# Top-k context gating of channels, then cross-attention and routed low-rank layers

A Trainium2 kernel in raw Bass, and a series of changes to it. Each change is traced through the code, then its result is given.

`phase_channels` walks eight batches in steps, with each engine running its own queue and semaphores carrying every order between queues. In step b TensorE transposes the normalised rows `xn` into `x_ps` and sums them with `sum_x`, while it already sums and transposes the context rows of batch b + 1. VectorE steers a threshold per context position towards the 154 largest keys, proves the count, falls back to an exact search in `settle`, and forms the masked maxima of older batches. ScalarE copies PSUM to SBUF, counts keys and writes `xn` for the next batch in `normalise`, and GpSimd does squares, powers and folded sums. There is one `xn` pair for all batches, and VectorE numbers its own dependent operations through `link` and the semaphore `chain`.

## The inputs

The reference program's inputs, by name, type and shape:

~~~text
x: float32 [8, 256, 1024]
ctx_4096: float32 [8, 256, 1024]
L0_xattn_conv_w: float32 [1, 2, 7]
L0_xattn_bn_gamma: float32 [1]
L0_xattn_bn_beta: float32 [1]
L0_ffn_A: float32 [8, 16, 1024]
L0_ffn_B: float32 [8, 1024, 16]
L0_ffn_Wr: float32 [8, 1024]
L0_ffn_br: float32 [8]
L1_ffn_W_base: float32 [1024, 1024]
L1_ffn_b_base: float32 [1024]
L1_ffn_W_router: float32 [8, 1024]
L1_ffn_A_stack: float32 [8, 16, 1024]
L1_ffn_B_stack: float32 [8, 1024, 16]
~~~

## The kernel

This version passes the check below. Parts that the changes do not touch are left out, as marked.

~~~python
from contextlib import ExitStack
import concourse.bass as bass
from concourse import mybir
ALU = mybir.AluOpType
ACT = mybir.ActivationFunctionType
AX_X = mybir.AxisListType.X
F32 = mybir.dt.float32
F16 = mybir.dt.float16
BF16 = mybir.dt.bfloat16
P = 128
B = 8
C = 256
D = 1024
CH = C // P
DC = D // P
NT = B * CH
HALF = 512
TOP = 154
TAPS = 7
H = 8
R = 16
HR = H * R
WA = HR + H
EPS_LN = 1e-5
EPS_BN = 1e-5
WS = 64.0
LORA = 2.0
KS = 1.0 / 256.0
WINDOW = 8
AIM = 149.6
QUANTILE, DENSITY = 0.213, 0.39
NEAR_ENOUGH = 13.0
FOLDS = 4
LINKS_A_ROUND = 70
TAKEN = -3.4028234663852886e38
# ... lines 36 to 40 left out
def after(tile):
    pair, slot = tile
    return (pair, 1) if slot == 0 else (pair + 1, 0)
def count(tile):
    return tile[0] + 1
def build_kernel(nc, x, ctx_in, conv_w, bn_gamma, bn_beta, A0, B0, Wr0, br0, W_base, b_base, Wr1, A1, B1, out):
    stack = ExitStack()
    with stack:
        def sb(name, shape, dt=F32, scope=stack):
            return scope.enter_context(nc.sbuf_tensor(name, shape, dt))
        def ps(name, shape, scope, dt=F32):
            return scope.enter_context(nc.psum_tensor(name, shape, dt))
        def sem(name):
            return stack.enter_context(nc.semaphore(name))
        def sems(name, n=2):
            return [sem(f"{name}{i}") for i in range(n)]
        base_hi = sb("base_hi", [P, DC, D], F16)
        base_lo = sb("base_lo", [P, DC, D], F16)
        down_hi = [sb(f"down_hi{i}", [P, DC, WA], F16) for i in range(2)]
        down_lo = [sb(f"down_lo{i}", [P, DC, WA], F16) for i in range(2)]
        up_hi = [sb(f"up_hi{i}", [P, D], F16) for i in range(2)]
        up_lo = [sb(f"up_lo{i}", [P, D], F16) for i in range(2)]
        ident = sb("ident", [P, P])
        ones = sb("ones", [P, P])
        minus_half = sb("minus_half", [P, 2])
        br_bc = sb("br_bc", [P, H])
        bias_bc = sb("bias_bc", [P, D])
        const_ready = sem("const_ready")
        small_in = sem("small_in")
        shared = sb("shared", [P, 4 * CH * 2 * D], F16)
        mask = shared[:, :].bitcast(BF16).rearrange("p (b l c) -> p b l c", b=B, l=DC)
        mean_x = sb("mean_x", [P, NT])
        rstd_x = sb("rstd_x", [P, NT])
        coef = sb("coef", [P, 2, B * DC])
        dcoef = sb("dcoef", [P, B * DC])
        phase_channels(nc, sb, ps, sem, sems, locals())
        resid = sb("resid", [P, NT, D])
        phase_apply(nc, sb, ps, sem, sems, locals())
        phase_stream(nc, sb, ps, sem, sems, locals())
def phase_channels(nc, sb, ps, sem, sems, env):
    x, ctx_in, W_base = env["x"], env["ctx_in"], env["W_base"]
    ident, ones, minus_half = env["ident"], env["ones"], env["minus_half"]
    mask, mean_x, rstd_x, coef, dcoef = (env[k] for k in ("mask", "mean_x", "rstd_x", "coef", "dcoef"))
    const_ready, small_in = env["const_ready"], env["small_in"]
    scope = ExitStack()
    with scope:
        x_in = [[sb(f"x_in{j}{h}", [P, D], F32, scope) for h in range(CH)] for j in range(2)]
        c_in = [[sb(f"c_in{j}{h}", [P, D], F32, scope) for h in range(CH)] for j in range(2)]
        c_sq = [sb(f"c_sq{h}", [P, D], BF16, scope) for h in range(CH)]
        xn = [sb(f"xn{h}", [P, D], F32, scope) for h in range(CH)]
        ones16 = sb("ones16", [P, 1], BF16, scope)
        xt = [sb(f"xt{j}", [P, DC, C], F32, scope) for j in range(2)]
        keys = [sb(f"keys{j}", [P, DC, C], F32, scope) for j in range(2)]
        shut = [sb(f"shut{u}", [P, C], F32, scope) for u in range(DC)]
        cruc = sb("cruc", [P, DC, C], F32, scope)
        w_in = [cruc[:, 4 * s:4 * s + 4, :].rearrange("p u c -> p (u c)") for s in range(2)]
        compared = [sb(f"compared{j}", [P, DC, C], BF16, scope) for j in range(2)]
        taken = sb("taken", [P, DC, C], BF16, scope)
        largest = sb("largest", [P, 2, DC], F32, scope)
        part_sums = sb("part_sums", [P, B * DC, C >> FOLDS], F32, scope)
        top8 = sb("top8", [P, 8], F32, scope)
        work = sb("work", [P, C], F32, scope)
        near = sb("near", [P, DC, 8], F32, scope)
        pick = sb("pick", [P, DC, 8], F32, scope)
        order = sb("order", [P, 1, 8], F32, scope)
        rank = sb("rank", [P, DC], F32, scope)
        level = sb("level", [P, DC], F32, scope)
        last_key = sb("last_key", [P, DC], F32, scope)
        reached = sb("reached", [P, DC], F32, scope)
        wrong = sb("wrong", [P, DC], F32, scope)
# ... lines 111 to 161 left out
        def into_down(i, c0, c1):
            d = {"hi": down_hi[i], "lo": down_lo[i]}
            return lambda part, half: d[part][:, 4 * half:4 * half + 4, c0:c1]
        def into_up(i):
            d = {"hi": up_hi[i], "lo": up_lo[i]}
            return lambda part, half: d[part][:, half * HALF:(half + 1) * HALF].rearrange("p (c n) -> p c n", c=4)
# ... lines 168 to 173 left out
        for n, item in enumerate(items):
            per_slot[n % 2] += 16 * (DC if item[4] == "up" else 1)
            arrived.append(per_slot[n % 2])
        def steps(eng, step, links=None):
            for b in (0, 1):
                step(0, b, b, True, True)
# ... lines 180 to 193 left out
        def before(g, j):
            return (g, 0) if j == 1 else (g - 1, 1)
        def next_to(g, j):
            return (g, 1) if j == 0 else (g + 1, 0)
        block = scope.enter_context(nc.Block())
        @block.sync
        def _(sp):
            sp.dma_start(taps[:, :], env["conv_w"].rearrange("a c t -> (a c t)").partition_broadcast(P)).then_inc(taps_in, 16)
            sp.dma_start(env["br_bc"][:, :], env["br0"].partition_broadcast(P)).then_inc(small_in, 16)
            sp.dma_start(env["bias_bc"][:, :], env["b_base"].partition_broadcast(P)).then_inc(small_in, 16)
            sp.dma_start(bn[:, 0:1], env["bn_gamma"].partition_broadcast(P)).then_inc(small_in, 16)
            sp.dma_start(bn[:, 1:2], env["bn_beta"].partition_broadcast(P)).then_inc(small_in, 16)
            def load_weights(n):
                src, rows, _, _, kind = items[n]
                s = n % 2
                sp.wait_ge(w_turned[s], n // 2)
                if kind == "up":
                    for c in range(DC):
                        sp.dma_start(w_in[s][:, c * P:(c + 1) * P].rearrange("p (h r) -> p h r", h=H),
                                     src[:, c]).then_inc(w_loaded[s], 16)
                else:
                    sp.dma_start(w_in[s][0:rows, :], src).then_inc(w_loaded[s], 16)
            def load(b, j, first=False):
                for h in range(CH):
                    if not first:
                        sp.wait_ge(c_turned, 4 * b - 4)
                    sp.dma_start(c_in[j][h][:, :], ctx_in[b, h * P:(h + 1) * P, :]).then_inc(c_loaded[j][h], 16)
                for h in range(CH):
                    if not first:
                        sp.wait_ge(x_normed, CH * b - CH)
                    sp.dma_start(x_in[j][h][:, :], x[b, h * P:(h + 1) * P, :]).then_inc(x_loaded[j][h], 16)
            for n in range(2):
                load_weights(n)
            load(1, 1, True)
            for n in range(2, len(items)):
                load_weights(n)
            with sp.Fori(1, B // 2) as g:
                for j in range(2):
                    load(2 * g + j, j)
        @block.scalar
        def _(act):
            for h in range(CH):
                act.dma_start(c_in[0][h][:, :], ctx_in[0, h * P:(h + 1) * P, :]).then_inc(c_loaded[0][h], 16)
                act.dma_start(x_in[0][h][:, :], x[0, h * P:(h + 1) * P, :]).then_inc(x_loaded[0][h], 16)
            def hi_parts(n):
                _, _, cols, dest, _ = items[n]
                s = n % 2
                act.wait_ge(w_turned[s], n // 2 + 1)
                for half in range(2):
                    src = w_ps[:, half * HALF:(half + 1) * HALF].rearrange("p (c n) -> p c n", c=4)[:, :, 0:cols]
                    last = act.activation(dest("hi", half), src, ACT.Copy, scale=WS)
                last.then_inc(w_hi, 1)
            def count(g, j, i, behind=2, here=False):
                act.wait_ge(aimed[j], 5 * g + i + 1)
                for u in range(DC):
# ... lines 249 to 256 left out
                    act.activation(keys[j][:, 2 * n:2 * n + 2, :],
                                   c_ps[:, (n % 2) * HALF:(n % 2 + 1) * HALF].rearrange("p (u c) -> p u c", u=2),
                                   ACT.Copy, scale=KS).then_inc(keys_copied, 1)
            def copy_x(b, j):
                for n in range(4):
                    act.wait_ge(x_turned, 4 * b + n + 1)
                    act.activation(xt[j][:, 2 * n:2 * n + 2, :],
                                   x_ps[:, (n % 2) * HALF:(n % 2 + 1) * HALF].rearrange("p (u c) -> p u c", u=2),
                                   ACT.Copy).then_inc(xt_copied, 1)
            def normalise(b, j):
                act.wait_ge(x_shift, 3 * b + 3)
                act.wait_ge(x_turned, 4 * b)
                for h in range(CH):
                    act.activation(xn[h][:, :], x_in[j][h][:, :], ACT.Identity, bias=shift[:, h:h + 1],
                                   scale=rs[:, h:h + 1]).then_inc(x_normed, 1)
            def step(g, j, behind, here, ahead):
                b = 2 * g + j
                old = behind >= 1 and (here or j == 0)
                if here:
                    act.wait_ge(keys_copied, 4 * b + 4)
                    count(g, j, 0, behind, here)
                if old:
                    count(*before(g, j), 4)
                if here:
                    count(g, j, 1, behind, here)
                    if behind >= 2:
                        act.wait_ge(split, b - 1)
                    copy_x(b, j)
                    count(g, j, 2, behind, here)
                if ahead:
                    normalise(b + 1, (j + 1) % 2)
                if here:
                    count(g, j, 3, behind, here)
                if old:
                    act.wait_ge(proven, b)
                    act.dma_start(mask[:, b - 1, :, :], taken[:, :, :]).then_inc(mask_stored, 16)
                if ahead:
                    copy_keys(b + 1, (j + 1) % 2)
# ... lines 295 to 301 left out
        def _(pool):
# ... lines 303 to 316 left out
            def square(g, j):
                for h in range(CH):
                    wait_alone(pool, const_ready, (c_loaded[j][h], 16 * g + 16), (moments, 2 * g + j))
                    pool.tensor_tensor(c_sq[h][:, :], c_in[j][h][:, :], c_in[j][h][:, :], ALU.mult).then_inc(squared, 1)
            def root(b, j):
                wait_alone(pool, const_ready, (spread, b + 1))
                pool.tensor_tensor(sd[j][:, :], v1[j][:, :], half_power[:, :], ALU.pow).then_inc(rooted, 1)
            def scale_and_shift(b):
                wait_alone(pool, const_ready, (x_stats, b + 1))
                pool.tensor_scalar(ve[:, :], mv[:, :, 1], EPS_LN, None, ALU.add).then_inc(x_eps, 1)
                wait_alone(pool, const_ready, (x_eps, b + 1), (x_normed, CH * b))
                pool.tensor_tensor(rs[:, :], ve[:, :], minus_half[:, :], ALU.pow).then_inc(x_rstd, 1)
                pool.tensor_scalar(minus_mean[:, :], mv[:, :, 0], -1.0, None, ALU.mult).then_inc(x_rstd, 1)
                wait_alone(pool, const_ready, (x_rstd, 2 * b + 2))
                pool.tensor_tensor(shift[:, :], minus_mean[:, :], rs[:, :], ALU.mult).then_inc(x_shift, 1)
                pool.tensor_copy(rstd_x[:, bass.ts(b, CH)], rs[:, :]).then_inc(x_shift, 1)
                pool.tensor_copy(mean_x[:, bass.ts(b, CH)], mv[:, :, 0]).then_inc(x_shift, 1)
            def gather(b):
                wait_alone(pool, const_ready, (split, b + 1))
                pool.tensor_copy(maps[:, 0, 0, b, 1:1 + DC], largest[:, 0, :]).then_inc(mapped, 1)
                pool.tensor_copy(maps[:, 1, 0, b, 1:1 + DC], largest[:, 1, :]).then_inc(mapped, 1)
                width = C // 2
                for n in range(FOLDS - 1):
                    pool.tensor_tensor(cruc[:, :, 0:width], cruc[:, :, 0:width], cruc[:, :, width:2 * width],
                                       ALU.add).then_inc(folded, 1)
                    width //= 2
                    wait_alone(pool, const_ready, (folded, (FOLDS - 1) * b + n + 1))
                pool.tensor_tensor(part_sums[:, bass.ts(b, DC), :], cruc[:, :, 0:width], cruc[:, :, width:2 * width],
                                   ALU.add).then_inc(mapped, 1)
            def step(g, j, behind, here, ahead):
                b = 2 * g + j
                if ahead:
                    square(*next_to(g, j))
                    scale_and_shift(b + 1)
                    root(b + 1, (j + 1) % 2)
                if behind >= 2:
                    gather(b - 2)
            square(0, 0)
            scale_and_shift(0)
            root(0, 0)
            pool.wait_ge(mapped, 1)
            steps(pool, step)
            pool.wait_ge(z_var, 1)
            pool.tensor_tensor(zr[:, :], zv[:, :], minus_half[:, :], ALU.pow).then_inc(z_rstd, 1)
        @block.tensor
        def _(pe):
            pe.wait_ge(const_ready, 16)
            def turn_weights(n):
                _, rows, cols, _, _ = items[n]
                s = n % 2
                pe.wait_ge(w_loaded[s], arrived[n])
                pe.wait_ge(w_split, n)
                for c in range(DC):
                    last = pe.transpose(w_ps[:, c * P:c * P + cols], w_in[s][0:rows, c * P:(c + 1) * P],
                                        ident[0:rows, 0:rows])
                last.then_inc(w_turned[s], 1)
            def turn(b, n, dst, src, turned, copied, first=False):
# ... lines 374 to 379 left out
                last.then_inc(turned, 1)
            def turn_x(b, groups, first=False):
                pe.wait_ge(x_normed, CH * b + CH)
                for n in groups:
                    turn(b, n, x_ps, xn, x_turned, xt_copied, first)
            def turn_keys(g, j, groups, first=False):
                for h in range(CH):
                    pe.wait_ge(c_loaded[j][h], 16 * g + 16)
                for n in groups:
                    turn(2 * g + j, n, c_ps, c_in[j], c_turned, keys_copied, first)
            def sum_keys(b, j, first=False):
                pe.wait_ge(squared, CH * b + CH)
                if not first:
                    pe.wait_ge(spread, b - 1)
                for c in range(DC):
                    for h in range(CH):
                        pe.matmul(mom_ps[j][:, 0, c:c + 1], c_in[j][h][:, c * P:(c + 1) * P], ones[:, 0:1],
                                  start=(h == 0), stop=(h == CH - 1))
                    for h in range(CH):
                        last = pe.matmul(mom_ps[j][:, 1, c:c + 1], c_sq[h][:, c * P:(c + 1) * P], ones16[:, :],
                                         start=(h == 0), stop=(h == CH - 1))
                last.then_inc(moments, 1)
            def sum_x(b):
                for c in range(DC):
                    for h in range(CH):
                        last = pe.matmul(sum_ps[:, bass.ds(DC * b + c, 1)], xn[h][:, c * P:(c + 1) * P], ones[:, 0:1],
                                         start=(h == 0), stop=(h == CH - 1))
                last.then_inc(x_summed, 1)
            def step(g, j, behind, here, ahead):
                b = 2 * g + j
                weights = range(4 * b, min(4 * b + 4, len(items))) if behind < 2 else ()
                for n in weights[0:1]:
                    turn_weights(n)
                if here:
                    turn_x(b, (0, 1), behind == 0)
                for n in weights[1:2]:
                    turn_weights(n)
                if ahead:
                    sum_keys(b + 1, (j + 1) % 2, behind == 0)
                if here:
                    sum_x(b)
                    turn_x(b, (2, 3))
                for n in weights[2:3]:
                    turn_weights(n)
                if ahead:
                    turn_keys(*next_to(g, j), (0, 1))
                for n in weights[3:4]:
                    turn_weights(n)
                if behind >= 1 and (here or j == 0):
                    pe.wait_ge(proof, b)
                    pe.matmul(any_ps[:, :], ones[:, :], n_wrong[:, :], start=True, stop=True).then_inc(proved, 1)
                if ahead:
                    turn_keys(*next_to(g, j), (2, 3))
            sum_keys(0, 0, True)
            turn_keys(0, 0, range(4), True)
            steps(pe, step)
            pe.wait_ge(mapped, 3 * B + 1)
            pe.wait_ge(maps_scaled, 2)
            pe.wait_ge(chain, 2 * TAPS)
            n = 0
            for ch in range(2):
                for shift, at in ((0, 256), (1, 128), (2, 0)):
                    n += 1
                    last = pe.matmul(x_ps[:, 0:2 * B * DC].rearrange("p (k b c) -> p k b c", k=2, b=B),
# ... lines 444 to 450 left out
        def _(dve):
            dve.wait_ge(taps_in, 16)
            dve.wait_ge(const_ready, 16)
            LEAD = 2 * TAPS
            for ch in range(2):
                for t in range(TAPS):
# ... lines 457 to 463 left out
                    dve.wait_ge(chain, ch * TAPS + t + 1)
            def lo_parts(n):
                _, _, cols, dest, _ = items[n]
                dve.wait_ge(w_hi, n + 1)
                for half in range(2):
                    src = w_ps[:, half * HALF:(half + 1) * HALF].rearrange("p (c n) -> p c n", c=4)[:, :, 0:cols]
                    last = dve.scalar_tensor_tensor(dest("lo", half), src, WS, dest("hi", half), ALU.mult, ALU.subtract)
                last.then_inc(w_split, 1)
            dve.wait_ge(small_in, 64)
            dve.memset(maps[:, :, :, :, :].rearrange("p a b c d -> p (a b c d)"), 0.0).then_inc(mapped, 1)
            links = {"base": LEAD, "n": 0}
            def link(ins, between=None):
                links["n"] += 1
                own = links["base"] + links["n"]
                ins.then_inc(chain, 1)
                if between is not None:
                    next(between, None)
                wait_alone(dve, const_ready, (chain, own))
            def first_aim(b, j):
                dve.wait_ge(moments, b + 1)
                link(dve.tensor_scalar(m1[j][:, :], mom_ps[j][:, 0, :], KS / C, None, ALU.mult))
                link(dve.tensor_tensor(bend[j][:, :], m1[j][:, :], m1[j][:, :], ALU.mult))
                link(dve.scalar_tensor_tensor(v1[j][:, :], mom_ps[j][:, 1, :], KS * KS / C, bend[j][:, :], ALU.mult,
                                              ALU.subtract))
                dve.tensor_scalar(v1[j][:, :], v1[j][:, :], 0.0, None, ALU.max).then_inc(spread, 1)
            def first_aim_end(b, j):
                dve.wait_ge(rooted, b + 1)
                dve.tensor_scalar(gain[j][:, :], sd[j][:, :], -1.0 / (C * DENSITY), None, ALU.mult)
                dve.scalar_tensor_tensor(lower[j][:, :], sd[j][:, :], QUANTILE, m1[j][:, :], ALU.mult,
                                         ALU.subtract).then_inc(aimed[j], 1)
            def steer_by(g, j, i, between=None):
                dve.wait_ge(counted[j], 5 * g + i + 1)
                link(dve.tensor_scalar(off[j][:, :], signs[j][:, :], 0.5, C / 2.0 - AIM, ALU.mult, ALU.add), between)
                dve.tensor_tensor(far[j][:, :], off[j][:, :], off[j][:, :], ALU.mult)
                if i > 0:
                    link(dve.scalar_tensor_tensor(bend[j][:, :], off[j][:, :], -1.0, back[j][:, :], ALU.mult,
                                                  ALU.mult), between)
                    link(dve.tensor_scalar(bend[j][:, :], bend[j][:, :], 1.0, 0.5, ALU.add, ALU.max), between)
                    link(dve.reciprocal(bend[j][:, :], bend[j][:, :]), between)
                    dve.tensor_tensor(gain[j][:, :], gain[j][:, :], bend[j][:, :], ALU.mult)
                link(dve.reciprocal(back[j][:, :], off[j][:, :]), between)
                link(dve.scalar_tensor_tensor(go[j][:, :], far[j][:, :], NEAR_ENOUGH, off[j][:, :], ALU.is_gt,
                                              ALU.mult), between)
                link(dve.tensor_tensor(go[j][:, :], go[j][:, :], gain[j][:, :], ALU.mult), between)
                dve.tensor_tensor(lower[j][:, :], lower[j][:, :], go[j][:, :], ALU.add).then_inc(aimed[j], 1)
                for _ in between or ():
                    pass
            def level_of(g, j):
                dve.wait_ge(counted[j], 5 * g + 5)
                dve.tensor_scalar(rank[:, :], signs[j][:, :], -0.5, TOP - C / 2.0, ALU.mult, ALU.add)
                link(dve.tensor_scalar(level[:, :], lower[j][:, :], -1.0, None, ALU.mult))
            def put_away(j):
                for u in range(DC):
                    last = dve.scalar_tensor_tensor(shut[u][:, :], keys[j][:, u, :], level[:, u:u + 1],
                                                    keys[j][:, u, :], ALU.is_ge, ALU.subtract, reverse1=True)
                link(last)
            def nearest():
                for u in range(DC):
                    dve.max(near[:, u, :], shut[u][:, :])
                    yield
            def crucial(j):
                for u in range(DC):
                    dve.tensor_tensor_reduce(out=cruc[:, u, :], in0=taken[:, u, :], in1=xt[j][:, u, :], scale=1.0,
                                             scalar=TAKEN, op0=ALU.mult, op1=ALU.max,
                                             accum_out=largest[:, 0, u:u + 1]).then_inc(crucial_done, 1)
                    yield
            def subcrucial(j, entered):
                for u in range(DC):
                    wait_alone(dve, const_ready, (crucial_done, entered + u + 1))
                    last = dve.tensor_tensor_reduce(out=shut[u][:, :], in0=xt[j][:, u, :], in1=cruc[:, u, :], scale=1.0,
                                                    scalar=TAKEN, op0=ALU.subtract, op1=ALU.max,
                                                    accum_out=largest[:, 1, u:u + 1])
                    yield
                last.then_inc(split, 1)
            def prove(b, j):
                link(dve.tensor_tensor(pick[:, :, :], order[:, :, :].broadcast_to([P, DC, 8]),
                                       rank[:, :].unsqueeze(2).broadcast_to([P, DC, 8]), ALU.is_equal))
                link(dve.tensor_tensor(pick[:, :, :], pick[:, :, :], near[:, :, :], ALU.mult))
                link(dve.tensor_reduce(last_key[:, :], pick[:, :, :], AX_X, ALU.add))
                dve.wait_ge(mask_stored, 16 * b)
                for u in range(DC):
                    last = dve.tensor_scalar(taken[:, u, :], keys[j][:, u, :], last_key[:, u:u + 1], None, ALU.is_ge,
                                             ALU.add, accum_out=reached[:, u:u + 1])
                link(last)
                dve.tensor_scalar(wrong[:, :], reached[:, :], float(TOP), None, ALU.not_equal, ALU.add,
                                  accum_out=n_wrong[:, :]).then_inc(proof, 1)
            def settle(b, j):
                dve.wait_ge(proved, b + 1)
                link(dve.tensor_copy(failed[:, :], any_ps[0:1, :]))
                again = dve.value_load(failed[0:1, 0:1], min_val=0, max_val=P * DC)
                n_rounds = (TOP + 7) // 8
                left = TOP - 8 * (n_rounds - 1)
                with dve.If(again > 0):
                    for u in range(DC):
                        dve.max(top8[:, :], keys[j][:, u, :])
                        dve.drain()
                        dve.match_replace(work[:, :], top8[:, :], keys[j][:, u, :], TAKEN)
                        dve.drain()
                        with dve.Fori(0, n_rounds - 2):
                            dve.max(top8[:, :], work[:, :])
                            dve.drain()
                            dve.match_replace(work[:, :], top8[:, :], work[:, :], TAKEN)
                            dve.drain()
                        dve.max(top8[:, :], work[:, :])
                        dve.drain()
                        dve.memset(top8[:, left:8], TAKEN)
                        dve.drain()
                        dve.match_replace(work[:, :], top8[:, :], work[:, :], TAKEN)
                        dve.drain()
                        dve.tensor_tensor(taken[:, u, :], work[:, :], keys[j][:, u, :], ALU.not_equal)
                        dve.drain()
                dve.sem_inc(proven, 1)
            def x_statistics(g, j):
                b = 2 * g + j
                for h in range(CH):
                    dve.wait_ge(x_loaded[j][h], 16 * g + 16)
                    for k in range(2):
                        last = dve.bn_stats(stats[:, h, k, :], x_in[j][h][:, k * HALF:(k + 1) * HALF])
                last.then_inc(x_parts, 1)
                wait_alone(dve, const_ready, (x_parts, b + 1), (x_shift, 3 * b))
                for h in range(CH):
                    last = dve.bn_aggr(mv[:, h, :], stats[:, h, :, :])
                last.then_inc(x_stats, 1)
            def step(g, j, behind, here, ahead):
                b = 2 * g + j
                prev = before(g, j)
                old = behind >= 1 and (here or j == 0)
                if behind >= 2:
                    wait_alone(dve, const_ready, (xt_copied, 4 * b - 4), (mapped, 3 * b - 5))
                if old:
                    steer_by(*prev, 3, crucial(j) if behind >= 2 else None)
                elif behind >= 2:
                    for _ in crucial(j):
                        pass
                weights = range(4 * b, min(4 * b + 3, len(items))) if behind < 2 else ()
                if behind == 1 and 4 * b - 1 < len(items):
                    lo_parts(4 * b - 1)
                if ahead:
                    x_statistics(*next_to(g, j))
                if here:
                    steer_by(g, j, 0, subcrucial(j, DC * (b - 2)) if behind >= 2 else None)
                    for n in weights[0:1]:
                        lo_parts(n)
                elif behind >= 2:
                    for _ in subcrucial(j, DC * (b - 2)):
                        pass
                if ahead:
                    first_aim(b + 1, (j + 1) % 2)
                if old:
                    level_of(*prev)
                    put_away(prev[1])
                if here:
                    steer_by(g, j, 1, nearest() if old else None)
                    for n in weights[1:2]:
                        lo_parts(n)
                elif old:
                    for _ in nearest():
                        pass
                if ahead:
                    first_aim_end(b + 1, (j + 1) % 2)
                if old:
                    prove(b - 1, prev[1])
                if here:
                    steer_by(g, j, 2)
                    for n in weights[2:3]:
                        lo_parts(n)
                if old:
                    settle(b - 1, prev[1])
            x_statistics(0, 0)
            first_aim(0, 0)
            first_aim_end(0, 0)
            steps(dve, step, links)
            t = {"n": 0}
            def then(ins):
                t["n"] += 1
                ins.then_inc(tail, 1)
                dve.wait_ge(tail, t["n"])
            dve.wait_ge(mapped, 3 * B + 1)
            dve.wait_ge(x_summed, B)
            then(dve.tensor_reduce(maps[:, 0, 1, :, 1:1 + DC], part_sums[:, :, :].rearrange("p (b c) n -> p b c n", b=B),
                                   AX_X, ALU.add))
# ... lines 645 to 650 left out
            N = float(B * D)
# ... lines 652 to 663 left out
            for k in range(2):
                then(dve.tensor_scalar(zc[:, k, :], zc[:, k, :], zg[:, k:k + 1], bn[:, 1:2], ALU.mult, ALU.add))
            dve.tensor_scalar(zc[:, :, :], zc[:, :, :], 0.0, None, ALU.max).then_inc(z_act_in, 1)
            dve.wait_ge(z_act, 1)
            then(dve.tensor_tensor(dcoef[:, :], coef[:, 0, :], coef[:, 1, :], ALU.subtract))
def phase_apply(nc, sb, ps, sem, sems, env):
    x, mask, mean_x, rstd_x, coef, dcoef, ident, resid = (
        env[k] for k in ("x", "mask", "mean_x", "rstd_x", "coef", "dcoef", "ident", "resid"))
    scope = ExitStack()
    with scope:
# ... lines 674 to 680 left out
        @block.sync
        def _(sp):
            for b in rounds(sp, B):
                for h in range(CH):
                    sp.wait_ge(added[h], b)
                    sp.dma_start(x_in[h][:, :], x[b, h * P:(h + 1) * P, :]).then_inc(x_loaded[h], 16)
        @block.scalar
        def _(act):
# ... lines 689 to 724 left out
def since(eng, *waits):
    for s, v in waits:
        if not (isinstance(v, int) and v <= 0):
            eng.wait_ge(s, v)
def wait_alone(eng, settled, *waits):
    waits = [(s, v if isinstance(v, int) else eng.to_reg(v)) for s, v in waits]
    eng.wait_ge(settled, 1)
    since(eng, *waits)
# ... lines 733 to 736 left out
class Norm:
    def __init__(self, name, sb, sem, scope, resid, ident, minus_half, settled, turned_ps, slots):
# ... lines 739 to 747 left out
        (self.part_stats, self.stats_ready, self.eps_added, self.rstd_ready, self.normed, self.turned,
         self.hi_ready, self.lo_ready) = (sem(f"{name}_{n}") for n in (
             "part", "stats", "eps", "rstd", "normed", "turned", "hi", "lo"))
    def vector_stats(self, dve, t, updated=None):
        if updated is not None:
            wait_alone(dve, self.settled, updated)
# ... lines 754 to 758 left out
    def pool_rstd(self, pool, t):
        wait_alone(pool, self.settled, (self.stats_ready, t + 1), (self.normed, t))
        pool.tensor_scalar(self.ve[:, :], self.mv[:, 1:2], EPS_LN, None, ALU.add).then_inc(self.eps_added, 1)
        pool.wait_ge(self.eps_added, t + 1)
        pool.tensor_tensor(self.rstd[:, :], self.ve[:, :], self.minus_half[:, 0:1], ALU.pow).then_inc(self.rstd_ready, 1)
# ... lines 764 to 772 left out
    def scalar_hi(self, act, t, s, used):
        since(act, (self.turned, t + 1), used)
        act.activation(self.hi[s][:, :], self.turned_ps[:, :], ACT.Copy).then_inc(self.hi_ready, 1)
    def vector_lo(self, dve, t, s):
        dve.wait_ge(self.hi_ready, t + 1)
        dve.tensor_tensor(self.lo[s][:, :], self.turned_ps[:, :], self.hi[s][:, :], ALU.subtract).then_inc(self.lo_ready, 1)
    def pairs(self, s, hi, lo, chunks=range(DC)):
        out = []
        for c in chunks:
# ... lines 782 to 784 left out
def upto(v):
    return min(v, NT) if isinstance(v, int) else v
def phase_stream(nc, sb, ps, sem, sems, env):
# ... lines 788 to 793 left out
    with scope:
# ... lines 795 to 800 left out
        def norm(name, slots):
            return Norm(name, sb, sem, scope, resid, ident, env["minus_half"], settled, turned_ps, slots)
        nl, nq, nf = norm("nl", 1), norm("nq", 1), norm("nf", 2)
        l_logit, l_e, l_score = (sb(f"l_{n}", [P, H], F32, scope) for n in ("logit", "e", "score"))
        f_e, f_m8, f_rest, f_kept, f_comb = (sb(f"f_{n}", [P, H], F32, scope) for n in ("e", "m8", "rest", "kept", "comb"))
        l_nmax, l_tot, l_inv, q_nmax, q_tot, q_inv, f_nmax, f_den, f_inv = (
            sb(n, [P, 1], F32, scope) for n in ("l_nmax", "l_tot", "l_inv", "q_nmax", "q_tot", "q_inv",
                                                "f_nmax", "f_den", "f_inv"))
        l_low, f_low = (sb(n, [P, HR], F32, scope) for n in ("l_low", "f_low"))
        l_low_hi, l_low_lo, f_low_hi, f_low_lo = (
            sb(n, [P, HR], F16, scope) for n in ("l_low_hi", "l_low_lo", "f_low_hi", "f_low_lo"))
        q_e = sb("q_e", [P, C], F32, scope)
        e_hi, e_lo = (sb(n, [P, C], F16, scope) for n in ("e_hi", "e_lo"))
        c_in = [sb(f"q_c_in{h}", [P, D], F32, scope) for h in range(CH)]
        part = env["shared"][:, 0:4 * CH * D].rearrange("p (k n) -> p k n", k=4)
        v_hi, v_lo = (part[:, k, :].rearrange("p (h d) -> p h d", h=CH) for k in (0, 1))
        k_hi, k_lo = (part[:, k, :].rearrange("p (c n) -> p c n", c=DC) for k in (2, 3))
        c_loaded = sems("q_c_loaded")
        k_turned, k_hi_ready, k_lo_ready, v_hi_ready, v_lo_ready = (
            sem(f"{n}") for n in ("k_turned", "k_hi_ready", "k_lo_ready", "v_hi_ready", "v_lo_ready"))
        l_projected, l_max, l_exp, l_scaled, l_turned, l_hi, l_lo = (
            sem(f"l_{n}") for n in ("projected", "max", "exp", "scaled", "turned", "hi", "lo"))
        f_projected, f_max, f_exp, f_scaled, f_turned, f_hi, f_lo, f_biased, f_stored = (
            sem(f"f_{n}") for n in ("projected", "max", "exp", "scaled", "turned", "hi", "lo", "biased", "stored"))
        q_scored, q_max, q_exp, q_inverse, q_turned, q_hi, q_lo = (
            sem(f"q_{n}") for n in ("scored", "max", "exp", "inverse", "turned", "hi", "lo"))
        l_full, l_added, q_full, q_added, f_full, f_added = (
            sem(n) for n in ("l_full", "l_added", "q_full", "q_added", "f_full", "f_added"))
        l_chain, f_chain = sem("l_chain"), sem("f_chain")
        L_LINKS, F_LINKS = 3, 9
# ... lines 831 to 838 left out
        def there(t):
            return not isinstance(t, int) or 0 <= t < NT
# ... lines 841 to 844 left out
        def base_block(n, place):
            return range(3 * n + place, min(3 * n + place + 1, DC)) if isinstance(n, int) else ()
        def base_part(part, o, half):
            return part[:, 4 * half:4 * half + 4, o * P:(o + 1) * P]
        block = scope.enter_context(nc.Block())
        @block.sync
        def _(sp):
            def step(g, s, n):
                for place in range(3):
                    for o in base_block(n, place):
                        sp.wait_ge(b_turned, o - 1 if o > 1 else 0)
                        sp.dma_start(b_in[o % 2][:, :], W_base[o * P:(o + 1) * P, :]).then_inc(b_loaded[o % 2], 16)
                if s == 1 and there(n + 1):
                    for h in range(CH):
                        since(sp, (k_turned, 2 * g + h + 1), (v_hi_ready, 2 * g + h + 1), (v_lo_ready, 2 * g + h + 1))
                        sp.dma_start(c_in[h][:, :], ctx_in[g + 1, h * P:(h + 1) * P, :]).then_inc(c_loaded[h], 16)
                if there(n - 3):
                    sp.wait_ge(f_added, 2 * (n - 3) + 2)
                    sp.dma_start(out[n - 3], resid[:, n - 3, :]).then_inc(f_stored, 16)
            for h in range(CH):
                sp.dma_start(c_in[h][:, :], ctx_in[0, h * P:(h + 1) * P, :]).then_inc(c_loaded[h], 16)
            steps(sp, step)
            sp.wait_ge(f_stored, 16 * NT)
        @block.gpsimd
        def _(pool):
            def step(g, s, n):
                if there(n - 2):
                    nf.pool_rstd(pool, n - 2)
                if there(n + 2):
                    nl.pool_rstd(pool, n + 2)
                if s == 1 and there(n):
                    for h in range(CH):
                        wait_alone(pool, settled, (v_hi_ready, 2 * g + h + 1))
                        pool.tensor_tensor(v_lo[:, h, :], c_in[h][:, :], v_hi[:, h, :], ALU.subtract).then_inc(v_lo_ready, 1)
                if there(n - 2):
                    wait_alone(pool, settled, (nf.normed, n - 1))
                    r = resid[:, n - 2, :]
                    pool.tensor_tensor(r, r, bias_bc[:, :], ALU.add).then_inc(f_biased, 1)
                if there(n):
                    nq.pool_rstd(pool, n)
# ... lines 885 to 888 left out
        def _(pe):
# ... lines 890 to 893 left out
            def rise(i, acc, cols, low_hi, low_lo, first):
                return product(pe, acc[:, :], [(low_hi[:, :], up_hi[i][:, cols]), (low_hi[:, :], up_lo[i][:, cols]),
                                               (low_lo[:, :], up_hi[i][:, cols])], first)
            def base(s, acc, cols, chunks):
                product(pe, acc[:, :], nf.pairs(s, lambda c: base_hi[:, c, cols], lambda c: base_lo[:, c, cols], chunks),
                        0 in chunks, False)
            def turn_keys(g, h, *free):
                since(pe, (c_loaded[h], 16 * g + 16), *free)
                for c in range(DC):
                    last = pe.transpose(turned_ps[:, c * P:(c + 1) * P], c_in[h][:, c * P:(c + 1) * P], ident[:, :])
                last.then_inc(k_turned, 1)
# ... lines 905 to 911 left out
            def step(g, s, n):
                m, k, fs = n - 1, n - 3, (s + 1) % 2
                L, Q, F = there(n), there(m), there(k)
# ... lines 915 to 981 left out
        def _(act):
# ... lines 983 to 992 left out
            def step(g, s, n):
                m, k, fs = n - 1, n - 3, (s + 1) % 2
                L, Q, F = there(n), there(m), there(k)
# ... lines 996 to 1039 left out
        def _(dve):
# ... lines 1041 to 1044 left out
            def gates(n, k, L, F):
                link = {"L": 0, "F": 0}
                def f_link(ins):
                    link["F"] += 1
                    ins.then_inc(f_chain, 1)
                def f_linked():
                    wait_alone(dve, settled, (f_chain, F_LINKS * k + link["F"]))
                def l_link(ins):
                    link["L"] += 1
                    ins.then_inc(l_chain, 1)
                def l_linked():
                    dve.wait_ge(l_chain, L_LINKS * n + link["L"])
                if F:
                    dve.wait_ge(f_projected, k + 1)
# ... lines 1059 to 1063 left out
                if F:
                    f_linked()
                    dve.tensor_scalar(f_nmax[:, :], f_nmax[:, :], 1.0 / WS, None, ALU.mult).then_inc(f_max, 1)
                if L:
                    l_linked()
# ... lines 1069 to 1104 left out
            def low_part(small, hi, lo, hi_ready, lo_ready, t):
                dve.wait_ge(hi_ready, t + 1)
                dve.tensor_tensor(lo[:, :], small, hi[:, :], ALU.subtract).then_inc(lo_ready, 1)
# ... lines 1108 to 1118 left out
            def step(g, s, n):
                m, k, fs = n - 1, n - 3, (s + 1) % 2
                L, Q, F = there(n), there(m), there(k)
# ... lines 1122 to 1178 left out
_INS = ["x", "ctx_4096", "L0_xattn_conv_w", "L0_xattn_bn_gamma", "L0_xattn_bn_beta", "L0_ffn_A", "L0_ffn_B",
        "L0_ffn_Wr", "L0_ffn_br", "L1_ffn_W_base", "L1_ffn_b_base", "L1_ffn_W_router", "L1_ffn_A_stack",
        "L1_ffn_B_stack"]
def kernel(**inputs):
# ... lines 1183 to 1188 left out
    for name in _INS:
        a = _np.ascontiguousarray(inputs[name])
        arrays[f"in_{name}_dram"] = a
        args.append(nc.dram_tensor(f"in_{name}_dram", a.shape, _mybir.dt.from_np(a.dtype), kind="ExternalInput").ap())
    out = nc.dram_tensor("out_0_dram", (B, C, D), F32, kind="ExternalOutput").ap()
# ... lines 1194 to 1197 left out
~~~

## The check

Each version is built for the chip and then run in the instruction-level simulator with its race detector on. The run must end, and the outputs must be finite and agree with the reference within bounds. A version can fail by a data race (a PSUM bank conflict among them), a semaphore race, a deadlock, NaN or inf, wrong values, a read of memory that it has not written, or a refusal by the build. The simulator fills memory that was never written with NaN and refuses most reads of bytes that still belong to an earlier tile.

## Change 1, to the kernel above

~~~diff
--- before.py
+++ after.py
@@ -7,6 +7,7 @@
 F32 = mybir.dt.float32
 F16 = mybir.dt.float16
 BF16 = mybir.dt.bfloat16
+U8 = mybir.dt.uint8
 P = 128
 B = 8
 C = 256
@@ -225,9 +226,12 @@
             for n in range(2):
                 load_weights(n)
             load(1, 1, True)
-            for n in range(2, len(items)):
+            load_weights(2)
+            load(2, 0)
+            for n in range(3, len(items)):
                 load_weights(n)
-            with sp.Fori(1, B // 2) as g:
+            load(3, 1)
+            with sp.Fori(2, B // 2) as g:
                 for j in range(2):
                     load(2 * g + j, j)
         @block.scalar
@@ -266,6 +270,7 @@
             def normalise(b, j):
                 act.wait_ge(x_shift, 3 * b + 3)
                 act.wait_ge(x_turned, 4 * b)
+                act.wait_ge(x_summed, b)
                 for h in range(CH):
                     act.activation(xn[h][:, :], x_in[j][h][:, :], ACT.Identity, bias=shift[:, h:h + 1],
                                    scale=rs[:, h:h + 1]).then_inc(x_normed, 1)
@@ -348,9 +353,10 @@
                 if ahead:
                     square(*next_to(g, j))
                     scale_and_shift(b + 1)
-                    root(b + 1, (j + 1) % 2)
                 if behind >= 2:
                     gather(b - 2)
+                if ahead:
+                    root(b + 1, (j + 1) % 2)
             square(0, 0)
             scale_and_shift(0)
             root(0, 0)
@@ -417,8 +423,8 @@
                 if ahead:
                     sum_keys(b + 1, (j + 1) % 2, behind == 0)
                 if here:
+                    turn_x(b, (2, 3))
                     sum_x(b)
-                    turn_x(b, (2, 3))
                 for n in weights[2:3]:
                     turn_weights(n)
                 if ahead:
@@ -607,8 +613,6 @@
                 elif behind >= 2:
                     for _ in subcrucial(j, DC * (b - 2)):
                         pass
-                if ahead:
-                    first_aim(b + 1, (j + 1) % 2)
                 if old:
                     level_of(*prev)
                     put_away(prev[1])
@@ -620,9 +624,11 @@
                     for _ in nearest():
                         pass
                 if ahead:
-                    first_aim_end(b + 1, (j + 1) % 2)
+                    first_aim(b + 1, (j + 1) % 2)
                 if old:
                     prove(b - 1, prev[1])
+                if ahead:
+                    first_aim_end(b + 1, (j + 1) % 2)
                 if here:
                     steer_by(g, j, 2)
                     for n in weights[2:3]:
~~~

The change prefetches batches 2 and 3, puts `sum_x` behind the second `turn_x`, adds a wait on `x_summed` to `normalise`, and moves `root` and `first_aim` later. Two things are to be checked: whether `x_summed` at `b` means that all earlier reads of `xn` have ended, and whether the moved `root` and `first_aim` leave no circular wait with `gather` and `crucial`.

TensorE issues `turn_x(b, (2, 3))` and then the 16 matmuls of `sum_x(b)`; the last carries `last.then_inc(x_summed, 1)`, one increment per batch. The Trainium skill's page "TensorE: Matmul & The Clock Gate" says that matmuls start and end in program order. `x_summed` at b therefore means that transposes and sums of batches 0 to b - 1 have finished with `xn`, and `normalise(b, j)` awaits that count before it writes. In ScalarE's step `copy_x`, which drains the transposes, precedes `normalise`, so TensorE can get there.

In step b VectorE first awaits `mapped` at `3 * b - 5`: one memset plus three increments from each gather through b - 3, all of earlier steps. `subcrucial` raises `split` to b - 1, which `gather(b - 2)` awaits. `first_aim(b + 1, ...)` awaits `moments` at b + 2; `sum_keys` needs `squared`, raised before `gather`, and `spread` at b. Then `spread` reaches b + 2, `root` raises `rooted`, and `first_aim_end` passes behind `prove`, which awaits an earlier step's mask store. None of these waits needs work that waits for it in turn.

Verdict: it passes the check.

Result: the version passed the check.

## Change 2, on top of change 1

~~~diff
--- before.py
+++ after.py
@@ -7,7 +7,6 @@
 F32 = mybir.dt.float32
 F16 = mybir.dt.float16
 BF16 = mybir.dt.bfloat16
-U8 = mybir.dt.uint8
 P = 128
 B = 8
 C = 256
@@ -434,6 +433,8 @@
                 if behind >= 1 and (here or j == 0):
                     pe.wait_ge(proof, b)
                     pe.matmul(any_ps[:, :], ones[:, :], n_wrong[:, :], start=True, stop=True).then_inc(proved, 1)
+                if here:
+                    sum_x(b)
                 if ahead:
                     turn_keys(*next_to(g, j), (2, 3))
             sum_keys(0, 0, True)
~~~

The change removes the unused `U8` name and adds a `sum_x(b)` call after the `any_ps` matmul, beside the one that follows `turn_x`. Two things are to be checked: whether the counts awaited on `x_summed` in `normalise` and before the tail match its increments per batch, and whether `xn` still holds batch `b` throughout every `sum_x(b)` that reads it.

A step with `here` set now calls `sum_x(b)` twice, and each call ends in `last.then_inc(x_summed, 1)`: two increments per batch, 16 in all. `normalise(b, j)` awaits `x_summed` at b, and the tail awaits `dve.wait_ge(x_summed, B)`, which is 8. The first call of batch 0 alone brings the count to 1, the value that `normalise(1, 1)` awaits.

In step 0 `x_turned` is then already 4, so ScalarE may write batch 1 into `xn[0]`. TensorE continues with `turn_keys(*next_to(g, j), (0, 1))`, skips the `any_ps` matmul because `behind` is 0, and reaches the second `sum_x(0)`. Its reads rest on `x_normed` at 2, batch 0's two writes; batch 1's write of `xn[0]` is the third. Nothing in either function orders that write against the second call, whose `start=(h == 0)` replaces good sums.

The same surplus is a second fault: the count is 2 after batch 0, so `normalise(2, 0)` is not held by `sum_x(1)`. That belongs to step 1, and step 0 comes first.

Verdict: it fails with a data race.

Result: the version failed with a data race.

~~~text
RaceCondition: Single-core race (core 0)
READ(xn0) without proper synchronization with prior op WRITE(xn0) which is Activation instruction #45, but this READ is only synchronized with Activation instructions through #44.
Prior Instruction I-229 : ACT Activation wait:S[x_summed]>=1 out=[dt.float32@xn0_set:[[1024, 128], [1, 1024]]] in=[dt.float32@x_in10_set:[[1024, 128], [1, 1024]], dt.float32@shift_set:[[2, 128], [1, 1]], dt.float32@rs_set:[[2, 128], [1, 1]], 0] func=ActivationFunctionType.Identity  update:S[x_normed]++1
Current Instruction I-1230 :  PE Matmult out=[dt.float32@some_ps_set:[[512, 128], [1, 1]]] in=[dt.float32@ones_set:[[128, 128], [1, 1]], dt.float32@xn0_set:[[1024, 128], [1, 128]]] start_tensor_calc=True stop_tensor_calc=False tile_size=(128, 128) tile_position=(0, 0) 
~~~

## Change 3, on top of change 1

~~~diff
--- before.py
+++ after.py
@@ -7,7 +7,6 @@
 F32 = mybir.dt.float32
 F16 = mybir.dt.float16
 BF16 = mybir.dt.bfloat16
-U8 = mybir.dt.uint8
 P = 128
 B = 8
 C = 256
@@ -270,7 +269,6 @@
             def normalise(b, j):
                 act.wait_ge(x_shift, 3 * b + 3)
                 act.wait_ge(x_turned, 4 * b)
-                act.wait_ge(x_summed, b)
                 for h in range(CH):
                     act.activation(xn[h][:, :], x_in[j][h][:, :], ACT.Identity, bias=shift[:, h:h + 1],
                                    scale=rs[:, h:h + 1]).then_inc(x_normed, 1)
@@ -353,10 +351,9 @@
                 if ahead:
                     square(*next_to(g, j))
                     scale_and_shift(b + 1)
+                    root(b + 1, (j + 1) % 2)
                 if behind >= 2:
                     gather(b - 2)
-                if ahead:
-                    root(b + 1, (j + 1) % 2)
             square(0, 0)
             scale_and_shift(0)
             root(0, 0)
@@ -423,8 +420,8 @@
                 if ahead:
                     sum_keys(b + 1, (j + 1) % 2, behind == 0)
                 if here:
+                    sum_x(b)
                     turn_x(b, (2, 3))
-                    sum_x(b)
                 for n in weights[2:3]:
                     turn_weights(n)
                 if ahead:
@@ -613,6 +610,8 @@
                 elif behind >= 2:
                     for _ in subcrucial(j, DC * (b - 2)):
                         pass
+                if ahead:
+                    first_aim(b + 1, (j + 1) % 2)
                 if old:
                     level_of(*prev)
                     put_away(prev[1])
@@ -624,11 +623,9 @@
                     for _ in nearest():
                         pass
                 if ahead:
-                    first_aim(b + 1, (j + 1) % 2)
+                    first_aim_end(b + 1, (j + 1) % 2)
                 if old:
                     prove(b - 1, prev[1])
-                if ahead:
-                    first_aim_end(b + 1, (j + 1) % 2)
                 if here:
                     steer_by(g, j, 2)
                     for n in weights[2:3]:
~~~

The change restores the earlier order of `root`, `sum_x`, `first_aim` and `first_aim_end`, drops the `x_summed` wait from `normalise` and the `U8` name, and keeps the early loads of batches 2 and 3. Two things are to be checked: whether the `x_turned` wait alone covers every `sum_x` read of `xn`, and whether `load(2, 0)` between weight loads waits on nothing that needs the later weights.

`sum_x(b)` is issued ahead of `turn_x(b, (2, 3))`. `turn` ends in `last.then_inc(turned, 1)`, so `x_turned` rises four times per batch and reaches 4b + 4 with the last transposes of group 3. By the Trainium skill's page "TensorE: Matmul & The Clock Gate" a transpose is a matmul, and matmuls end in program order. All 16 `sum_x(b)` matmuls have therefore read `xn` when `normalise(b + 1, ...)` passes `act.wait_ge(x_turned, 4 * b)` with its own b, and no `x_summed` wait is needed.

`load(2, 0)` awaits `c_turned` at 4 and `x_normed` at 2. The first count comes from `turn_keys(0, 0, range(4), True)`, which TensorE runs before `steps` on rows loaded from ScalarE's queue. The second is batch 0's `normalise`, whose waits are `x_shift` at 3 and `x_turned` at 0; `scale_and_shift(0)` and `x_statistics(0, 0)` feed it, both before `steps`. None of these lines waits on a weight. Items 0 to 2 are issued before `load(2, 0)`, and item 3 follows once those counts and its own wait, `w_turned[1]` at 1, are met.

Verdict: it passes the check.

Result: the version passed the check.

## Change 4, on top of change 3

~~~diff
--- before.py
+++ after.py
@@ -351,9 +351,10 @@
                 if ahead:
                     square(*next_to(g, j))
                     scale_and_shift(b + 1)
-                    root(b + 1, (j + 1) % 2)
                 if behind >= 2:
                     gather(b - 2)
+                if ahead:
+                    root(b + 1, (j + 1) % 2)
             square(0, 0)
             scale_and_shift(0)
             root(0, 0)
@@ -420,8 +421,8 @@
                 if ahead:
                     sum_keys(b + 1, (j + 1) % 2, behind == 0)
                 if here:
+                    turn_x(b, (2, 3))
                     sum_x(b)
-                    turn_x(b, (2, 3))
                 for n in weights[2:3]:
                     turn_weights(n)
                 if ahead:
@@ -610,8 +611,6 @@
                 elif behind >= 2:
                     for _ in subcrucial(j, DC * (b - 2)):
                         pass
-                if ahead:
-                    first_aim(b + 1, (j + 1) % 2)
                 if old:
                     level_of(*prev)
                     put_away(prev[1])
@@ -623,9 +622,11 @@
                     for _ in nearest():
                         pass
                 if ahead:
-                    first_aim_end(b + 1, (j + 1) % 2)
+                    first_aim(b + 1, (j + 1) % 2)
                 if old:
                     prove(b - 1, prev[1])
+                if ahead:
+                    first_aim_end(b + 1, (j + 1) % 2)
                 if here:
                     steer_by(g, j, 2)
                     for n in weights[2:3]:
~~~

The change moves `root` behind `gather`, `sum_x` behind the second `turn_x`, `first_aim` behind the `nearest` pass, and `first_aim_end` behind `prove`. Two things are to be checked: whether the waits among `root`, `gather`, `first_aim` and `subcrucial` can all be met in the new order, and whether the `x_turned` wait in `normalise` implies that `sum_x` has finished reading `xn`.

GpSimd's step b now runs `gather(b - 2)` and then `root(b + 1, ...)`. `gather` awaits `split` at b - 1, which `subcrucial` raises during `steer_by(g, j, 0, ...)`, ahead of `first_aim`. `first_aim(b + 1, ...)` awaits `moments` at b + 2; `sum_keys` needs `squared`, raised before `gather`, and `spread` at b from an earlier step. It raises `spread` to b + 2, `root` answers with `rooted`, and `first_aim_end` follows behind `prove`. All these waits can be met.

TensorE now issues `turn_x(b, (2, 3))` first and `sum_x(b)` behind it. `normalise(2, 0)` awaits `x_shift` at 9, raised by GpSimd, and `x_turned` at 8, raised by the last transposes of `turn_x(1, (2, 3))`. The 16 matmuls of `sum_x(1)` come later in the queue, so their end is not implied by that count, and `normalise` holds no wait on `x_summed`. ScalarE can write batch 2 into `xn[0]` while the first matmul of `sum_x(1)`, chunk 0 into column 8 of `sum_ps`, is still to read batch 1 from it.

Verdict: it fails with a data race.

Result: the version failed with a data race.

~~~text
RaceCondition: Single-core race (core 0)
WRITE(xn0) without proper synchronization with prior op READ(xn0) which is PE instruction #225, but this WRITE is only synchronized with PE instructions through #224.
Prior Instruction I-1312 :  PE Matmult out=[dt.float32@some_ps_set+8:[[512, 128], [1, 1]]] in=[dt.float32@ones_set:[[128, 128], [1, 1]], dt.float32@xn0_set:[[1024, 128], [1, 128]]] start_tensor_calc=True stop_tensor_calc=False tile_size=(128, 128) tile_position=(0, 0) 
Current Instruction I-302 : ACT Activation wait:S[x_turned]>=8 out=[dt.float32@xn0_set:[[1024, 128], [1, 1024]]] in=[dt.float32@x_in00_set:[[1024, 128], [1, 1024]], dt.float32@shift_set:[[2, 128], [1, 1]], dt.float32@rs_set:[[2, 128], [1, 1]], 0] func=ActivationFunctionType.Identity  update:S[x_normed]++1
~~~
